# A change to a kernel

A Trainium2 kernel in raw Bass. Each change is traced through the code before it is run; then its result is given, and at the end why.

## The inputs

From the reference program:

~~~python
kernel_name = 'mk_gnn_preln_d2_gnn_r8_99d4df'
~~~

The reference program's inputs, by name, type and shape:

~~~text
x: float32 [6250, 256]
src: int32 [206250]
dst: int32 [206250]
edge_type_8: int32 [206250]
L0_gnn_weight: float32 [8, 256, 256]
L0_gnn_bias: float32 [256]
L1_gnn_W: float32 [256, 256]
L1_gnn_b: float32 [256]
~~~

## The kernel

This version passes the check below. Parts that the changes do not touch are left out, as marked.

~~~python
import concourse.bass as bass
from concourse import mybir
from contextlib import ExitStack
P = 128
LOT = 3
WIN = 16
HALF = 64
LOTS = 11
SUB = 8
SPAN = 4
PAIR = 2
PAD_DST = 30000.0
PAD_NEXT = 31000.0
FAR = 64.0
GROUP = 4
EARLY_GROUPS = 6
STAGED_GROUPS = 3
FIRST_BATCHES = 3
MOVE_SLOTS = 5
BATCH = 5
BATCHES = (5, 5, 5, 5, 5, 5, 5, 3, 2, 2, 2, 2, 1, 1, 2)
HALVES = 2
RING0 = 7
HOTS = 5
AHEAD = 4
LOT_BANKS = 2
LOTS_PER_BANK = 2
NHOT = 8
WRAP = 3
COUNT_BANK = 2
NCOUNT = 3
IOTA_BANK = 5
LEAD = 3
PARTS = ((0, 8), (1, 7), (2, 6), (3, 4, 5))
SEAM = 5
PACE = 3.85
FIRST_WIN = 13
NOUT = 4
LATE_TILE = 30
WIDE = 8
WIDEN_AHEAD = 2
class Dims:
    def __init__(self, n, e, d, rel):
        self.n, self.e, self.d, self.rel = n, e, d, rel
        self.nb = d // P
        self.cps = LOT * LOTS
        self.chunks = -(-e // P)
        self.segs = -(-self.chunks // self.cps)
        self.tiles = -(-(n + HALF) // P)
        self.kt = -(-(self.segs + 1) * LOTS // P)
        self.ncol = self.kt * P * LOT
# ... lines 52 to 55 left out
        self.groups = -(-self.tiles // GROUP)
        self.batches = len(BATCHES)
        ends = [sum(BATCHES[:b + 1]) for b in range(self.batches)]
        assert ends[-1] == self.tiles
        self.batch = [(e - m, e) for e, m in zip(ends, BATCHES)]
        self.group = [(GROUP * g, min(GROUP * (g + 1), self.tiles)) for g in range(self.groups)]
        self.last_rows = n - (P * (self.tiles - 1) - HALF)
def ahead(value):
    return not isinstance(value, int) or value > 0
def program(nc, x, src, dst, etype, w0, b0, w1, b1, out):
    f32, bf16, i32, i16 = mybir.dt.float32, mybir.dt.bfloat16, mybir.dt.int32, mybir.dt.int16
    ALU, ACT, AX = mybir.AluOpType, mybir.ActivationFunctionType, mybir.AxisListType
    D = Dims(x.shape[0], src.shape[0], x.shape[1], w0.shape[0])
    N, E, DF, R, NB, KT, T = D.n, D.e, D.d, D.rel, D.nb, D.kt, D.tiles
    DF3 = 3 * DF
    LIM = 2 * P - WIN
    table0 = nc.dram_tensor("table0", (T * P, DF), f32).ap()
    table1 = nc.dram_tensor("table1", (T * P, 2 * DF), f32).ap()
    table1_any = nc.dram_tensor("table1_any", (T * P, DF3), bf16).ap()
    x1_d = nc.dram_tensor("x1_d", (T * P, DF), f32).ap()
    ends_d = nc.dram_tensor("ends_d", (2, D.ncol + SPAN), f32).ap()
    records = nc.dram_tensor("records", (D.ncol * P + (SPAN + 1) * P, 2), i16).ap()
    offs_d = nc.dram_tensor("offs_d", (KT, P), i32).ap()
    whole = ExitStack()
    with whole:
        def sb(name, shape, dt, ctx=whole):
            return ctx.enter_context(nc.sbuf_tensor(name, shape, dt))
        def sem(name, ctx=whole):
            return ctx.enter_context(nc.semaphore(name))
# ... lines 85 to 89 left out
        LE = LOT * P
# ... lines 91 to 100 left out
        ps_slot = whole.enter_context(nc.psum_tensor("ps_slot", [P, 6, 512], f32))
        ps_proj = whole.enter_context(nc.psum_tensor("ps_proj", [P, 512], f32))
        ps_aux = whole.enter_context(nc.psum_tensor("ps_aux", [P, 512], f32))
        with ExitStack() as pro:
# ... lines 105 to 108 left out
            S = {k: sem("p_" + k) for k in names}
            BT = 5
            XL = [(a, min(a + BT, T)) for a in range(0, T, BT)]
            NX = len(XL)
            s_t0 = sem("p_t0")
            s_x = [sem(f"p_x_{i}") for i in range(len(XL))]
            er = [sb(f"er{i}", [P, KT, LE], i32, pro) for i in range(4)]
            rec = sb("rec", [P, KT, LE, 2], i16, pro)
# ... lines 117 to 121 left out
            KC = KT * LOT
# ... lines 123 to 148 left out
            FULLT = (N - HALF) // P
# ... lines 150 to 163 left out
                def compare_ends():
                    eng.wait_ge(S["ends"], 1)
                    eng.wait_ge(S["padf"], 1)
                    eng.dma_start(ends_d[:, D.ncol:D.ncol + SPAN], padf[:, :]).then_inc(S["endw"], 16)
                    for i in range(2):
                        eng.dma_start(ends_d[i, 0:D.ncol].rearrange("(k p q) -> p k q", p=P, q=LOT),
                                      ends[:, i, :].rearrange("p (k q) -> p k q", q=LOT)).then_inc(S["endw"], 16)
                    eng.wait_ge(S["endw"], 48)
                    for i, (r, o) in enumerate(((1, 0), (0, 1))):
                        eng.dma_start(near[:, i, :], ends_d[r, o:o + D.ncol].rearrange("(p c) -> p c", p=P)).then_inc(S["near"], 16)
                def window_starts():
                    eng.wait_ge(S["rel"], 1)
                    eng.dma_start(offs_d, relT[:, :]).then_inc(S["offw"], 16)
                    eng.wait_ge(S["offw"], 16)
                    row = offs_d.rearrange("(o k) p -> o (k p)", o=1)[:, 0:D.segs * LOTS].rearrange("o (s j) -> o s j", j=LOTS)
                    eng.dma_start(offr[:, :, 0:LOTS], row).then_inc(S["offrd"], 16)
# ... lines 180 to 206 left out
                def store_records():
                    eng.wait_ge(S["rec"], 2)
                    eng.dma_start(records[0:D.ncol * P, :].rearrange("(k p j) q -> p k (j q)", p=P, j=LE),
                                  rec[:, :, :, :].rearrange("p k j q -> p k (j q)")).then_inc(S["recw"], 16)
                    eng.dma_start(records[D.ncol * P:(D.ncol + SPAN + 1) * P, :].rearrange("(c e) q -> c (e q)", c=SPAN + 1), padr[:, :]).then_inc(S["recw"], 16)
                def root(li):
                    a, b = XL[li]
                    eng.wait_ge(S["agg"], li + 1)
                    eng.activation(rs[:, a:b], mv[:, a:b, 1], ACT.Sqrt, bias=eps[:, :]).then_inc(S["sd"], 1)
                def first(li):
                    eng.wait_ge(S["nbias"], li + 1)
                    a, b = XL[li]
                    for t in range(a, b):
                        last = eng.activation(xres[:, t, :], xres[:, t, :], ACT.Relu, scale=rs[:, t:t + 1], bias=nb[:, t:t + 1])
                    last.then_inc(S["h32"], 1)
                def copy_weights(r):
                    eng.wait_ge(S["wtp"], r + 1)
                    eng.activation(w0t[:, r, :, :].rearrange("p b o -> p (b o)"), ps_slot[:, (n_edge + r) % 6, 0:NB * DF], ACT.Copy).then_inc(S["wcp"], 1)
                def copy_keys(i):
                    eng.wait_ge(S["etp"], i + 1)
                    dest = (idxT[:, :], keyT[:, :])[i // KT]
                    k = i % KT
                    m = min(P, D.cols // LOT - k * P)
                    eng.activation(dest[:, k * LE:k * LE + m * LOT].rearrange("p (l q) -> p q l", q=LOT),
                                   ps_slot[:, i % 6, 0:LE].rearrange("p (q l) -> p q l", q=LOT)[:, :, 0:m], ACT.Copy).then_inc(S["acp"], 1)
# ... lines 232 to 287 left out
            def _(eng):
                seg_f, base, rel, orig = (small[:, i, :] for i in range(4))
                ne = [0]
                def step(ins):
                    ne[0] += 1
                    ins.then_inc(S["epse"], 1)
                    if ahead(ne[0]):
                        eng.wait_ge(S["epse"], ne[0])
# ... lines 296 to 308 left out
                def edge_offsets():
                    step(eng.tensor_reduce(base, ends[:, 0, :].rearrange("p (k q) -> p k q", q=LOT), AX.X, ALU.min))
                    step(eng.tensor_tensor(rel, base, orig, ALU.subtract))
                    step(eng.tensor_scalar(rel, rel, 0.0, float(LIM), ALU.max, ALU.min))
                    step(eng.tensor_tensor(base, rel, orig, ALU.add))
                def edge_keys():
                    bc = small[:, 1, :].unsqueeze(2).to_broadcast([P, KT, LE])
                    step(eng.tensor_tensor(ef[2][:, :, :], ef[3][:, :, :], bc, ALU.subtract))
                    step(eng.scalar_tensor_tensor(ef[1][:, :, :], er[2][:, :, :], float(WIN), ef[2][:, :, :], ALU.mult, ALU.add))
                def edge_sources():
                    eng.tensor_scalar(ef[0][:, :, :], er[1][:, :, :], float(HALF), None, ALU.add).then_inc(S["edge"], 1)
                def stats(li):
                    a, b = XL[li]
                    n_x = (a == 0) + (min(b, FULLT + 1) > max(a, 1)) + (b == T)
                    eng.wait_ge(s_x[li], 16 * n_x)
                    for t in range(a, b):
                        last = eng.bn_stats(st6[:, t, :], xres[:, t, :])
                    last.then_inc(S["stat"], 1)
                    eng.wait_ge(S["stat"], li + 1)
                    for t in range(a, b):
                        last = eng.bn_aggr(mv[:, t, :], st6[:, t, :])
                    last.then_inc(S["agg"], 1)
                def scales(li):
                    a, b = XL[li]
                    eng.wait_ge(S["sd"], li + 1)
                    eng.reciprocal(rs[:, a:b], rs[:, a:b]).then_inc(S["rstd"], 1)
                    eng.wait_ge(S["rstd"], li + 1)
                    eng.scalar_tensor_tensor(nb[:, a:b], mv[:, a:b, 0], -1.0, rs[:, a:b], ALU.mult, ALU.mult).then_inc(S["nbias"], 1)
                def chunks_below(first_i, end_i):
                    eng.wait_ge(S["wst"], 1)
                    for i in range(first_i, end_i, 2):
                        eng.tensor_scalar(below[:, i, :], wst[:, :], ends[:, 1, i:i + 1], None, ALU.is_gt).then_inc(S["below_odd"], 1)
                def copy_starts():
                    eng.wait_ge(S["etp"], n_edge)
                    eng.tensor_copy(relT[:, :], ps_slot[0:KT, (n_edge - 1) % 6, 0:P]).then_inc(S["ecp"], 1)
                    eng.wait_ge(S["ecp"], 1)
                    eng.memset(small[:, 5, 0:1], 0.0).then_inc(S["rel"], 1)
# ... lines 346 to 373 left out
                CHECK_PARTS = 11
# ... lines 375 to 451 left out
        def shared(layer):
            return dict(table=(table0, table1_any)[layer], table1=table1_any, out=out, idxT=idxT, ident=ident,
                        w0t=w0t, w1=w1, b1=b1, bias0=bias0, dinv=dinv, ps_slot=ps_slot, ps_proj=ps_proj,
                        ps_aux=ps_aux, x=x, src=src, dst=dst, etype=etype, x1_d=x1_d)
# ... lines 456 to 464 left out
def finishing(nc, D, layer, V, ctx, path):
    f32, bf16 = mybir.dt.float32, mybir.dt.bfloat16
    ALU, ACT = mybir.AluOpType, mybir.ActivationFunctionType
    first = layer == 0
    R = D.rel if first else 1
    NB, DF, DF3, T = D.nb, D.d, 3 * D.d, D.tiles
    xres, ps_proj, dinv = V.get("xres"), V["ps_proj"], V["dinv"]
    def sb(name, shape, dt):
        return ctx.enter_context(nc.sbuf_tensor(f"{name}_{path}{layer}", shape, dt))
    def sem(name):
        return ctx.enter_context(nc.semaphore(f"{path}{layer}_{name}"))
# ... lines 476 to 492 left out
    E = {k: sem("e_" + k) for k in ("stat", "agg", "cnt", "v2", "sd", "r2", "a", "ab", "h32", "hi", "r1",
                                    "mid", "lo", "st", "y", "z", "o", "self_mm", "deg", "xin")}
    def tile_io(eng, t, n=None):
# ... lines 496 to 531 left out
    def finish_dve(eng, t, n=None):
# ... lines 533 to 563 left out
    def scale(eng, t, n):
        eng.wait_ge(s_proj, n + 1)
        eng.scalar_tensor_tensor(y[:, :], ps_proj[:, 0:DF], dinv[:, bass.ds(t, 1)], V["bias1"][:, :],
                                 ALU.mult, ALU.add).then_inc(s_x1, 1)
    def leaky(eng, n):
        eng.wait_ge(s_x1, n + 1)
        eng.scalar_tensor_tensor(h32[:, :], y[:, :], 0.2, y[:, :], ALU.mult, ALU.max).then_inc(E["y"], 1)
    def residual(eng, n):
        eng.wait_ge(E["y"], n + 1)
        eng.wait_ge(E["xin"], 16 * (n + 1))
        if ahead(16 * n):
            eng.wait_ge(E["o"], 16 * n)
        eng.tensor_tensor(z[:, :], h32[:, :], x1[:, :], ALU.add).then_inc(E["z"], 1)
    def project(eng, t, part, act_share=True):
# ... lines 578 to 597 left out
def project_at(t):
    return (t + 1) * LOTS + (1 if t >= LATE_TILE else 3), (t + 1) * LOTS + (3 if t >= LATE_TILE else 7)
def chain_at(t):
    base = (t + 1) * LOTS + (5 if t >= LATE_TILE else 9)
    return base, base + 1, base + 2
class Plan:
    def __init__(self, D):
        self.nlot = D.segs * LOTS
# ... lines 606 to 629 left out
        stored = [chain_at(end - 1)[2] + (5 if end > LATE_TILE else 7) for _, end in D.batch]
        stored[-1] = self.nlot + SEAM
        self.units, self.stash, self.pieces = [], [], {}
# ... lines 633 to 636 left out
        while todo or half or n < self.tail:
# ... lines 638 to 643 left out
            while (half or todo) and pe + 1.2 <= limit and len(self.pieces.get(n, ())) < (2 if n < self.counts_end else 4):
                if n < self.counts_end and (n in self.pieces or n - 1 in self.pieces):
                    break
                if not half:
                    u = self.choose(D, n, todo, counted, stored)
                    if u is None:
                        break
                    if u[0] >= EARLY_GROUPS and self.moved is None:
                        raise ValueError("the sums of the first groups have not left")
                    todo.discard(u)
                    if not self.stash or self.stash[-1][0] != u[1]:
                        self.stash.append((u[1], n, len(self.units)))
                    self.units.append((u[0], u[1], u[0] not in started, len(self.stash) - 1))
                    started.add(u[0])
                self.pieces.setdefault(n, []).append((len(self.units) - 1, half))
                half = 1 - half
                pe += 0.1 + 0.45 * BATCHES[self.units[-1][1]]
                if not half and self.moved is None and len(self.units) == EARLY_GROUPS * FIRST_BATCHES:
                    self.moved, self.moved_slot = len(self.units), n + 2
            n += 1
        self.work = n
        self.first_slot, self.last_slot = {}, {}
        for m in sorted(self.pieces):
            for u, half in self.pieces[m]:
                self.first_slot.setdefault(u, m)
                self.last_slot[u] = m
        self.group_done = {g: max(i for i, u in enumerate(self.units) if u[0] == g) for g in range(D.groups)}
        ready = sorted((max(self.last_slot[self.group_done[g]] + 1, self.tail + 2), t)
                       for g, (a, end) in enumerate(D.group) for t in range(a, end))
        order = [u for n in sorted(self.pieces) for u in self.pieces[n]]
        early = sum(len(self.pieces[n]) for n in self.pieces if n < self.counts_end)
        self.bank = [0 if i < early else (i - early) % 4 for i in range(len(order))]
        self.before = [max([j for j in range(i) if self.bank[j] == self.bank[i]], default=None) for i in range(len(order))]
        self.fin, slot, here = {}, self.tail, 0
        self.order = [t for _, t in ready]
# ... lines 679 to 688 left out
    def place_widening(self, D):
        self.wide = [(u, t) for u, x in enumerate(self.units) for t in range(BATCHES[x[1]])]
        self.wide_first, self.used_first = [], []
        for u, x in enumerate(self.units):
            m = BATCHES[x[1]]
            self.wide_first.append(self.wide_first[-1] + BATCHES[self.units[u - 1][1]] if u else 0)
            self.used_first.append(self.used_first[-1] + BATCHES[self.units[u - 1][1]] - 1 if u else 0)
        self.widen = {}
        slot = 0
        for i, (u, t) in enumerate(self.wide):
            free = self.last_slot[self.wide[i - WIDE][0]] if i >= WIDE else 0
            slot = max(slot, free, self.first_slot[u] - WIDEN_AHEAD)
            self.widen.setdefault(slot, []).append(i)
    def place_counts(self):
        self.count_buf, self.count_before, self.count_turn = [], [], []
        last = {}
        turns = [0] * 5
        for u in range(len(self.units)):
            n = self.first_slot[u]
            allowed = 2 if n < self.counts_end + 4 else 3 if n < self.nlot + 4 else 5
            buf = min(range(allowed), key=lambda i: last.get(i, -1))
            self.count_buf.append(buf)
# ... lines 711 to 713 left out
            last[buf] = u
    def choose(self, D, n, todo, counted, stored):
        def fits(g, b):
            if self.moved is None:
                return g < EARLY_GROUPS and b < FIRST_BATCHES
            if EARLY_GROUPS <= g < 2 * EARLY_GROUPS:
                return n >= self.moved_slot + MOVE_SLOTS
            return n >= max(counted[-1], self.moved_slot + MOVE_SLOTS) + (MOVE_SLOTS if g < EARLY_GROUPS else 0)
        ready = [u for u in todo if n >= max(counted[u[0]], stored[u[1]]) and fits(*u)]
        if not ready:
            return None
        now = self.stash[-1][0] if self.stash else 0
        return min(ready, key=lambda u: (u[1] != now, u[1], u[0]))
def both_layers(nc, D, V):
    f32, bf16, i16, i32 = mybir.dt.float32, mybir.dt.bfloat16, mybir.dt.int16, mybir.dt.int32
    ALU, ACT, AX = mybir.AluOpType, mybir.ActivationFunctionType, mybir.AxisListType
    f32r = mybir.dt.float32r
    R, NB, DF, DF3, T, SEGS = D.rel, D.nb, D.d, 3 * D.d, D.tiles, D.segs
    DF2 = 2 * DF
    NQ = NB * R
    W = R * WIN
    LIM = 2 * P - WIN
    MW = T * PAIR
    NW = D.nw
    HW = P // HALVES
    HSUB = HW // SUB
    GC = GROUP * P
    PL = Plan(D)
# ... lines 742 to 744 left out
    sums_d = nc.dram_tensor("sums_d", (P, NB, EARLY_GROUPS * GC), f32).ap()
    degrees_d = nc.dram_tensor("degrees_d", (D.sets * P, SUB), f32).ap()
    u8 = mybir.dt.uint8
    counts_d = nc.dram_tensor("counts_d", (T * HALVES, P, T * HW), u8).ap()
    dense_bank = (ps_aux[:, :], ps_slot[:, COUNT_BANK + 3, :], ps_slot[:, COUNT_BANK + 2, :], ps_slot[:, COUNT_BANK + 1, :])
    close_bank = (ps_slot[:, 0, 0:DF], ps_slot[:, 1, 0:DF], ps_slot[:, 2, 0:DF], ps_proj[:, 0:DF])
    NCLOSE = len(close_bank)
    with ExitStack() as ctx:
        def sb(name, shape, dt):
            return ctx.enter_context(nc.sbuf_tensor(f"{name}_f", shape, dt))
        def sem(name):
            return ctx.enter_context(nc.semaphore(f"f_{name}"))
        acc = sb("acc", [P, NQ, (WRAP + 1) * P], f32)
        rows = sb("rows", [P, RING0 * LOT * DF], f32)
        rows0 = rows[:, :].rearrange("p (k c d) -> p k c d", c=LOT, d=DF)
        onehot = sb("onehot", [P, HOTS, LOT, W], f32)
# ... lines 761 to 769 left out
        LOOK = (SPAN + 1) * P
# ... lines 771 to 789 left out
        UNIT = GROUP * HALVES * BATCH * HW
# ... lines 791 to 795 left out
        HC = (EARLY_GROUPS - STAGED_GROUPS) * GC + T * P - 2 * EARLY_GROUPS * GC
# ... lines 797 to 800 left out
        OWN = 2 * NOUT + 8
# ... lines 802 to 818 left out
        s_b3 = sem("bias_moved")
        s_rows = [sem(f"rows{k}") for k in range(RING0)]
        s_gap = sem("gap")
        s_oh = sem("onehot")
        s_deg = sem("degrees")
        s_do = [sem(f"degrees_out{b}") for b in range(D.sets)]
        s_di = [sem(f"degrees_in{b}") for b in range(D.sets)]
        s_pe = sem("lot_summed")
        s_acc = sem("lot_added")
        s_ring = sem("acc_ring")
# ... lines 829 to 852 left out
        s_xt = [sem(f"xt{i}") for i in range(2)]
        s_st = [sem(f"stored{i}") for i in range(2)]
        E = {k: sem("e_" + k) for k in ("x0", "x1", "stat", "agg", "v2", "sd", "r2", "a", "ab", "h32", "hi", "lo")}
        s_zero = sem("zero")
# ... lines 857 to 862 left out
        def ring_ops(s):
            return sum((1 if r % WRAP == 0 else 0) * 2 + (1 if (r - 1) % WRAP else 0) for r in range(1, s))
        def ring_before(s):
            if s == 0:
                return 0
            return ring_ops(s) + (1 if s % WRAP == 0 else 0)
        def block_of(t):
            return (t % WRAP) * P
        FILLS = -(-LOTS // LOTS_PER_BANK)
        def fill_of(n):
            s, j = divmod(n, LOTS)
            return s * FILLS + j // LOTS_PER_BANK
        def lots_until(f):
            s, i = divmod(f, FILLS)
            return s * LOTS + min((i + 1) * LOTS_PER_BANK, LOTS)
        def lot_part(n):
            a = (n % LOTS) % LOTS_PER_BANK * NQ * WIN
            return ps_slot[:, fill_of(n) % LOT_BANKS, a:a + NQ * WIN]
        def look_of(t):
            return t * D.nw // P
        def parts_of(t):
            return 1 if t in (0, T - 1) else 2
        def counts_stored(g):
            end = D.group[g][1]
            parts = 16 * sum(parts_of(t) for t in range(end))
            return [(s_cw[i], parts) for i in range(2)] + [(s_co[i], 16 * end) for i in range(2)]
        def parts_stored(t):
            return [sum(16 if k >= D.batch[-1][0] else 32 for k in range(i, t + 1, 2)) for i in range(2)]
        def x_home(t):
            return xlast if t == T - 1 else xt[:, t % 2, :]
        def counts_of(u):
            g, b = PL.units[u][0:2]
            h = (D.group[g][1] - D.group[g][0]) * HALVES
            m = BATCHES[b] * HW
            return abufs[PL.count_buf[u]][:, 0:h * m].rearrange("p (h c) -> p h c", h=h)
        def wide_of(i, u):
            g = PL.units[u][0]
            return wide[:, i % WIDE, 0:(D.group[g][1] - D.group[g][0]) * P].bitcast(f32r)
        def count_bank(w):
            return ps_slot[:, COUNT_BANK + w % NCOUNT, :]
        def turned(b):
            return count_bank(PL.turn_win[b]).bitcast(bf16)
        def piece_no(u, half):
            return 2 * u + half
        def group_columns(g, moved):
            n = (D.group[g][1] - D.group[g][0]) * P
            if g >= 2 * EARLY_GROUPS:
                return sums_h, (g - EARLY_GROUPS - STAGED_GROUPS) * GC, n
            if g >= EARLY_GROUPS:
                return sums_e, (g - EARLY_GROUPS) * GC, n
            if not moved:
                return sums_e, g * GC, n
            if g >= STAGED_GROUPS:
                return sums_h, (g - STAGED_GROUPS) * GC, n
            return sums_l, g * GC, n
        LAST = len(PL.stash) - 1
        last_rows = rows[:, 0:BATCHES[-1] * DF2].rearrange("p (t d) -> p t d", d=DF2)
        def stash_of(k):
            return last_rows if k == LAST else stash[:, k % 2, :, :]
        def parts_home(t):
            a = D.batch[-1][0]
            return last_rows[:, t - a, :] if t >= a else hs[:, t % 2, :]
        def place(t):
            g, i = divmod(t, GROUP)
            home, a, _ = group_columns(g, True)
            return home, a + i * P
        def chain_slots(t):
            if t < T - 2:
                return chain_at(t)
            base = PL.nlot + 1 + 2 * (t - (T - 2))
            return base, base + 1, base + 2
        STAGE_A = {chain_slots(t)[0]: t for t in range(T)}
        STAGE_B = {chain_slots(t)[1]: t for t in range(T)}
        STAGE_C = {chain_slots(t)[2]: t for t in range(T)}
# ... lines 937 to 939 left out
        def _(eng):
            eng.iota(iota_m[:, :], [[int(FAR), PAIR], [1, T]], base=0, channel_multiplier=0,
                     allow_small_or_imprecise_dtypes=True).then_inc(s_iota, 1)
            def look(b):
                if b > 0:
                    eng.wait_ge(s_kw, 2 * b)
                eng.indirect_dma_start(recs[:, :], None, V["records"],
                                       bass.IndirectOffsetOnAxis(ap=V["firstx"][:, b:b + 1], axis=0)).then_inc(s_look[b % 2], 16)
            def fetch(b):
                eng.wait_ge(s_off, b + 1)
                for i in range(SPAN):
                    eng.indirect_dma_start(recs[:, i * 2 * P:(i + 1) * 2 * P], None, V["records"],
                                           bass.IndirectOffsetOnAxis(ap=record[:, i:i + 1], axis=0)).then_inc(s_rec, 16)
            for n in range(PL.nlot):
                if n in PL.look:
                    look(PL.look[n])
                if n in PL.fetch:
                    fetch(PL.fetch[n])
                k = n % RING0
                if n >= RING0:
                    eng.wait_ge(s_pe, n - RING0 + 1)
                for c in range(LOT):
                    eng.indirect_dma_start(rows0[:, k, c, :], None, V["table0"],
                                           bass.IndirectOffsetOnAxis(ap=idxT[:, n * LOT + c:n * LOT + c + 1], axis=0)).then_inc(s_rows[k], 16)
            for k in range(T):
                eng.wait_ge(s_lk, k + 1)
                eng.wait_ge(s_xi[k % NOUT], 16 * (k // NOUT + 1))
                if k >= NOUT:
                    eng.wait_ge(s_o[k % NOUT], 16 * (k // NOUT))
                eng.tensor_tensor(zz[:, k % NOUT, :], hh[:, k % 4, :], xin[:, k % NOUT, :], ALU.add).then_inc(s_z, 1)
        @block.sync
        def _(eng):
            def load_x(t):
                if t == T - 1:
                    eng.wait_ge(E["x0"], 2)
                elif t >= 2:
                    eng.wait_ge(s_st[t % 2], 32 * (t // 2))
                if t == 0:
                    eng.wait_ge(E["x0"], 1)
                    eng.dma_start(xt[HALF:P, 0, :], V["x"][0:HALF, :]).then_inc(s_xt[0], 16)
                elif t == T - 1:
                    eng.dma_start(xlast[0:D.last_rows, :], V["x"][D.n - D.last_rows:D.n, :]).then_inc(s_xt[t % 2], 16)
                else:
                    eng.dma_start(xt[:, t % 2, :], V["x"][t * P - HALF:(t + 1) * P - HALF, :]).then_inc(s_xt[t % 2], 16)
            def store(t):
                eng.wait_ge(E["hi"], t + 1)
                eng.wait_ge(E["lo"], t + 1)
                if t < D.batch[-1][0]:
                    eng.dma_start(table1[t * P:(t + 1) * P, :], hs[:, t % 2, :]).then_inc(s_st[t % 2], 16)
                eng.dma_start(x1_d[t * P:(t + 1) * P, :], x_home(t)).then_inc(s_st[t % 2], 16)
            def load_stash(k):
                b, slot, u = PL.stash[k]
                a, end = D.batch[b]
                if k == LAST:
                    return
                if k >= 2:
                    eng.wait_ge(s_dn, piece_no(PL.stash[k - 1][2], 0))
                for i in range(2):
                    eng.wait_ge(s_st[i], parts_stored(end - 1)[i])
                eng.dma_start(stash[:, k % 2, 0:end - a, :], table1[a * P:end * P, :].rearrange("(t p) d -> p t d", p=P)).then_inc(s_hsin[k % 2], 16)
            def load_counts(u):
                g, b = PL.units[u][0:2]
                before = PL.count_before[u]
                if before is not None:
                    eng.wait_ge(s_wide, PL.wide_first[before] + BATCHES[PL.units[before][1]])
                elif PL.count_buf[u] == 2:
                    eng.wait_ge(s_cnt, D.nsub)
# ... lines 1007 to 1009 left out
                for done, value in counts_stored(g):
                    eng.wait_ge(done, value)
                (h, h_end), (a, end) = D.group[g], D.batch[b]
                eng.dma_start(counts_of(u), counts_d[h * HALVES:h_end * HALVES, :, a * HW:end * HW].rearrange("h p c -> p h c")).then_inc(s_ab[PL.count_buf[u]], 16)
            def move_away():
                eng.wait_ge(s_da, piece_no(PL.moved, 0))
                eng.dma_start(sums_d, sums_e[:, :, :]).then_inc(s_away, 16)
            def move_back():
                eng.wait_ge(s_away, 16)
                for done, value in counts_stored(D.groups - 1):
                    eng.wait_ge(done, value)
                eng.dma_start(sums_l, sums_d[:, :, 0:STAGED_GROUPS * GC]).then_inc(s_back, 16)
                eng.wait_ge(s_cnt, D.nsub)
                eng.dma_start(sums_h[:, :, 0:(EARLY_GROUPS - STAGED_GROUPS) * GC], sums_d[:, :, STAGED_GROUPS * GC:EARLY_GROUPS * GC]).then_inc(s_back, 16)
            def load_second():
                eng.wait_ge(s_proj, T)
                eng.wait_ge(s_ring, ring_ops(SEGS))
                eng.dma_start(w1s, V["w1"].rearrange("(b p) o -> p b o", p=P)).then_inc(s_w1, 16)
                eng.dma_start(bias1, V["b1"].rearrange("(o d) -> o d", o=1).to_broadcast([P, DF])).then_inc(s_w1, 16)
            def load_x1(k):
                t = PL.order[k]
                if k >= NOUT:
                    eng.wait_ge(s_z, k - NOUT + 1)
                else:
                    eng.wait_ge(s_proj, T)
                    eng.wait_ge(s_ring, ring_ops(SEGS))
                for i in range(2):
                    eng.wait_ge(s_st[i], parts_stored(t)[i])
                eng.dma_start(xin[:, k % NOUT, :], x1_d[t * P:(t + 1) * P, :]).then_inc(s_xi[k % NOUT], 16)
            def windows_of(b):
                return min(P, D.nsub - b * P), b * (P // D.nw)
            def degrees_out(b):
                m = windows_of(b)[0]
                eng.wait_ge(s_deg, b + 1)
                eng.dma_start(degrees_d[b * P:b * P + m, :], degrees[0:m, b % 2, :]).then_inc(s_do[b], 16)
            def degrees_in(b):
                m, t = windows_of(b)
                eng.wait_ge(s_do[b], 16)
                with nc.allow_non_contiguous_dma(reason="a thousand degrees change from windows to partitions"):
                    eng.dma_start(dinv[:, t:t + m // D.nw],
                                  degrees_d[b * P:b * P + m, :].rearrange("(t w) s -> (w s) t", w=D.nw)).then_inc(s_di[b], 16)
            def put_out(k):
                t = PL.order[k]
                eng.wait_ge(s_z, k + 1)
                if t == 0:
                    eng.dma_start(V["out"][0:HALF, :], zz[HALF:P, k % NOUT, :]).then_inc(s_o[k % NOUT], 16)
                elif t == T - 1:
                    eng.dma_start(V["out"][D.n - D.last_rows:D.n, :], zz[0:D.last_rows, k % NOUT, :]).then_inc(s_o[k % NOUT], 16)
                else:
                    eng.dma_start(V["out"][t * P - HALF:(t + 1) * P - HALF, :], zz[:, k % NOUT, :]).then_inc(s_o[k % NOUT], 16)
            eng.wait_ge(s_bp, 5)
            eng.dma_start(bias3[:, :], bias_w).then_inc(s_b3, 16)
            loaded_u, loaded_k, stored = 0, 0, 0
            for n in range(PL.slots + 4):
                if n < PL.nlot and n % LOTS == (5 if n >= 2 * LOTS else 0):
                    load_x(n // LOTS)
                if n == PL.nlot - 1:
                    load_x(T - 1)
                if n in PL.degree_out:
                    degrees_out(PL.degree_out[n])
                if n in PL.degree_in:
                    degrees_in(PL.degree_in[n])
                if n - 1 in STAGE_C:
                    store(STAGE_C[n - 1])
                    stored = STAGE_C[n - 1] + 1
                while loaded_u < len(PL.units) and PL.first_slot[loaded_u] <= n + 4 and D.batch[PL.units[loaded_u][1]][1] <= stored:
                    k = PL.units[loaded_u][3]
                    if k == loaded_k:
                        load_stash(k)
                        loaded_k += 1
                    load_counts(loaded_u)
                    loaded_u += 1
                if n == PL.moved_slot:
                    move_away()
                if n == PL.counts_end:
                    move_back()
                if n == PL.tail - 2:
                    load_second()
                for k in PL.fin.get(n + 1, ()):
                    if k >= NOUT:
                        put_out(k - NOUT)
                    load_x1(k)
            for k in range(T - NOUT, T):
                put_out(k)
            for i in range(NOUT):
                eng.wait_ge(s_o[i], 16 * ((T + NOUT - 1 - i) // NOUT))
        @block.scalar
        def _(eng):
            def wrap(s):
                eng.wait_ge(s_acc, s * LOTS)
                eng.activation(acc[:, :, 0:P], acc[:, :, WRAP * P:(WRAP + 1) * P], ACT.Copy).then_inc(s_ring, 1)
            def clear(a, done):
                eng.activation(acc[:, :, a:a + P], ident[:, :].unsqueeze(1).to_broadcast([P, NQ, P]), ACT.Copy, scale=0.0).then_inc(done, 1)
            def clear_tile(t):
                eng.wait_ge(s_proj, t + 1)
                clear(block_of(t), s_ring)
            def evacuate(w):
                h = w // HSUB
                if w % HSUB == 0 and h >= 2:
                    eng.wait_ge(s_cw[h % 2], 16 * sum(parts_of(t) for t in range(h // HALVES)))
                    eng.wait_ge(s_own, h - 1)
                eng.wait_ge(s_cnt, w + 1)
                eng.activation(staging[:, h % 2, :, (w % HSUB) * SUB:(w % HSUB + 1) * SUB],
                               count_bank(w)[:, 0:SPAN * MW].rearrange("p (d t) -> p t d", t=T), ACT.Copy).then_inc(s_ev, 1)
            def copy_keys(b):
                if b >= 2:
                    eng.wait_ge(s_hot, P * (b - 1))
                eng.wait_ge(s_tp, b + 1)
                keys, lows = (turned(b)[:, i * SPAN * P:(i + 1) * SPAN * P].rearrange("p (s w) -> p s w", s=SPAN) for i in range(2))
                eng.activation(key_e[:, b % 2, :, :, :].rearrange("p w s q -> p s w q"),
                               keys.unsqueeze(3).to_broadcast([P, SPAN, P, 2]), ACT.Copy).then_inc(s_ke, 1)
                eng.activation(lo_e[:, b % 2, :, :].rearrange("p w s -> p s w"), lows, ACT.Copy).then_inc(s_ke, 1)
            def own_columns(h):
                t = h // HALVES
                return t * HW, (t + 1) * HW
            def store_others(h):
                a, b = own_columns(h)
                flat = staging[:, h % 2, :, :].rearrange("p t w -> p (t w)")
                eng.wait_ge(s_ev, (h + 1) * HSUB)
                if a > 0:
                    eng.dma_start(counts_d[h, :, 0:a], flat[:, 0:a]).then_inc(s_cw[h % 2], 16)
                if b < T * HW:
                    eng.dma_start(counts_d[h, :, b:T * HW], flat[:, b:T * HW]).then_inc(s_cw[h % 2], 16)
            def store_own(h):
                a, b = own_columns(h)
                eng.wait_ge(s_own, h + 1)
                eng.dma_start(counts_d[h, :, a:b], own[:, h % 2, :]).then_inc(s_co[h % 2], 16)
            def stage_a(t):
                eng.wait_ge(E["v2"], t + 1)
                eng.activation(r2[:, :], v2[:, :], ACT.Sqrt).then_inc(E["sd"], 1)
            def stage_b(t):
                eng.wait_ge(E["ab"], t + 1)
                if t >= 2:
                    eng.wait_ge(s_st[t % 2], 32 * (t // 2))
                eng.activation(hs[:, t % 2, DF:DF2], x_home(t), ACT.Relu, scale=ab[:, 0:1], bias=ab[:, 1:2]).then_inc(E["h32"], 1)
                eng.wait_ge(E["h32"], t + 1)
                eng.activation(parts_home(t)[:, 0:DF].bitcast(f32r), hs[:, t % 2, DF:DF2], ACT.Copy).then_inc(E["hi"], 1)
            def widen(i):
                u, t = PL.wide[i]
                if i >= WIDE:
                    v, q = PL.wide[i - WIDE]
                    if q == BATCHES[PL.units[v][1]] - 1:
                        eng.wait_ge(s_dn, piece_no(v, 1) + 1)
                    else:
                        eng.wait_ge(s_used, PL.used_first[v] + q + 1)
                eng.wait_ge(s_ab[PL.count_buf[u]], 16 * PL.count_turn[u])
                counts = counts_of(u)[:, :, t * HW:(t + 1) * HW]
                eng.activation(wide_of(i, u).rearrange("p (h c) -> p h c", c=HW), counts, ACT.Copy).then_inc(s_wide, 1)
            def build_gap(n):
                if n >= 2:
                    eng.wait_ge(s_oh, n - 1)
                for c in range(LOT):
                    last = eng.activation(gap[:, n % 2, c, :], iota[:, :], ACT.Abs, scale=-1.0, bias=V["key"][:, n * LOT + c:n * LOT + c + 1])
                last.then_inc(s_gap, 1)
            def build_onehot(n):
                eng.wait_ge(s_gap, n + 1)
                if n >= HOTS:
                    eng.wait_ge(s_pe, n - HOTS + 1)
                eng.activation(onehot[:, n % HOTS, :, :], gap[:, n % 2, :, :], ACT.Relu, scale=-1.0, bias=1.0).then_inc(s_oh, 1)
            def copy_numbers():
                eng.wait_ge(s_nt, 1)
                eng.activation(number_rows[:, 0:SPAN * P], turned_numbers[:, 0:SPAN * P], ACT.Copy).then_inc(s_nr, 1)
                eng.activation(number_rows[0:MW, SPAN * P:(SPAN + 1) * P], turned_numbers[0:MW, SPAN * P:(SPAN + 1) * P], ACT.Copy).then_inc(s_nr, 1)
            build_gap(0)
            for n in range(AHEAD):
                build_gap(n + 1)
                build_onehot(n)
# ... lines 1177 to 1179 left out
            for n in range(PL.slots):
                if n + AHEAD < PL.nlot:
                    if n + AHEAD + 1 < PL.nlot:
                        build_gap(n + AHEAD + 1)
                    build_onehot(n + AHEAD)
# ... lines 1185 to 1191 left out
                s, j = divmod(n, LOTS)
                if n < PL.nlot and s > 0:
                    if j == 0 and s % WRAP == 0:
                        wrap(s)
                    if j == 2 and s % WRAP == 0:
                        eng.wait_ge(s_ring, ring_before(s))
                        clear(WRAP * P, s_ring)
                    if j == 10 and (s - 1) % WRAP:
                        clear_tile(s - 1)
                if n in STAGE_A:
# ... lines 1202 to 1210 left out
        def _(eng):
            def values(a, most, why):
                return nc.values_load_multi_w_load_instructions(
                    a, engines=(mybir.EngineType.DVE,), min_val=0, max_val=most, skip_runtime_bounds_check_because=why)[1]
            def starts(s):
                return values(V["offr"][0:1, s, 0:LOTS], LIM, "the window starts are clamped to 0..LIM when they are computed")
            def accumulate(n, off):
                s, j = divmod(n, LOTS)
                eng.wait_ge(s_pe, lots_until(fill_of(n)))
                if n > 0:
                    eng.wait_ge(s_acc, n)
                if n == 0:
                    eng.wait_ge(s_zero, 2)
                if n == LOTS:
                    eng.wait_ge(s_zero, WRAP + 1)
                if j == 0 and s > 0:
                    eng.wait_ge(s_ring, ring_before(s))
                a = block_of(s)
# ... lines 1229 to 1231 left out
            def stage_a(t):
                eng.wait_ge(s_proj, t + 1)
                eng.wait_ge(s_xt[t % 2], 16 * (t // 2 + 1))
                eng.tensor_tensor(x_home(t), ps_proj[:, 0:DF], x_home(t), ALU.add).then_inc(E["x1"], 1)
                eng.wait_ge(E["x1"], t + 1)
                eng.bn_stats(st6[:, :], x_home(t)).then_inc(E["stat"], 1)
                eng.wait_ge(s_di[look_of(t)], 16)
                eng.wait_ge(E["stat"], t + 1)
                eng.tensor_scalar(v2[:, 1:2], dinv[:, t:t + 1], 1.0, None, ALU.add)
                eng.bn_aggr(mv[:, :], st6[:, :]).then_inc(E["agg"], 1)
                eng.wait_ge(E["agg"], t + 1)
                eng.tensor_scalar(v2[:, 0:1], mv[:, 1:2], 1e-5, None, ALU.add).then_inc(E["v2"], 1)
            def stage_b(t):
                eng.wait_ge(E["sd"], t + 1)
                eng.reciprocal(r2[:, :], r2[:, :]).then_inc(E["r2"], 1)
                eng.wait_ge(E["r2"], t + 1)
                eng.tensor_scalar(dinv[:, t:t + 1], r2[:, 1:2], 1.0, None, ALU.mult)
                eng.tensor_tensor(ab[:, 0:1], r2[:, 0:1], r2[:, 1:2], ALU.mult).then_inc(E["a"], 1)
                eng.wait_ge(E["a"], t + 1)
                eng.scalar_tensor_tensor(ab[:, 1:2], mv[:, 0:1], -1.0, ab[:, 0:1], ALU.mult, ALU.mult).then_inc(E["ab"], 1)
            def stage_c(t):
                eng.wait_ge(E["hi"], t + 1)
                eng.tensor_tensor(parts_home(t)[:, DF:DF2].bitcast(f32r), hs[:, t % 2, DF:DF2], parts_home(t)[:, 0:DF], ALU.subtract).then_inc(E["lo"], 1)
            def offsets(b, step):
# ... lines 1256 to 1260 left out
                found = recs[:, :].rearrange("p (e q) -> p e q", q=2)[:, :, 0]
                done = 2 * (b * (SUB + 1) + sum(len(part) for part in PARTS[:step]))
                for v in PARTS[step]:
                    if done > 0:
# ... lines 1265 to 1269 left out
                    done += 2
                if step == len(PARTS) - 1:
                    eng.wait_ge(s_less, done)
                    eng.tensor_scalar(record[:, :], n_less[:, 0:SUB].rearrange("p (i q) -> p i q", q=PAIR)[:, :, 0],
# ... lines 1274 to 1290 left out
            def build_hot(w):
                b, k = divmod(w, P)
                eng.wait_ge(s_ke, 2 * (b + 1))
                if w >= NHOT:
                    eng.wait_ge(s_cnt, w - NHOT + 1)
                if w == 0:
                    eng.wait_ge(s_np, 1)
                eng.tensor_tensor(hot_m[:, w % NHOT, :, :].rearrange("p s (m q) -> p s m q", q=2),
                                  m_numbers.rearrange("p (m q) -> p m q", q=2).unsqueeze(1).to_broadcast([P, SPAN, MW // 2, 2]),
                                  key_e[:, b % 2, k, :, :].unsqueeze(2).to_broadcast([P, SPAN, MW // 2, 2]), ALU.is_equal)
                eng.tensor_tensor(hot_lo[:, w % NHOT, :, :], lo_numbers,
                                  lo_e[:, b % 2, k, :].unsqueeze(1).to_broadcast([P, P, SPAN]), ALU.is_equal).then_inc(s_hot, 1)
            def add_own(h):
                eng.wait_ge(s_ev, (h + 1) * HSUB)
                if h >= 2:
                    eng.wait_ge(s_co[h % 2], 16 * (h // 2))
                t, d = h // HALVES, (h % HALVES) * HW
                eng.tensor_tensor(own[:, h % 2, :], staging[:, h % 2, t, :], identb[:, d:d + HW], ALU.add).then_inc(s_own, 1)
            def add_dense(u, half):
                i = piece_no(u, half)
                first = PL.units[u][2]
                g = PL.units[u][0]
                home, a, n = group_columns(g, u >= PL.moved)
                eng.wait_ge(s_dn, i + 1)
                if first and EARLY_GROUPS <= g < 2 * EARLY_GROUPS:
                    eng.wait_ge(s_away, 16)
                if first and g >= 2 * EARLY_GROUPS:
                    eng.wait_ge(s_cnt, D.nsub)
                if u >= PL.moved and g < EARLY_GROUPS:
                    eng.wait_ge(s_back, 32)
                if i >= 2:
# ... lines 1322 to 1353 left out
            for n in range(PL.slots):
                ended = n - 1
                if 0 <= ended < PL.nlot and ended + 1 == lots_until(fill_of(ended)):
                    for lot in range(lots_added, ended + 1):
                        s, j = divmod(lot, LOTS)
# ... lines 1359 to 1385 left out
        def _(eng):
            def sum_lot(n):
                o = lot_part(n)
                k = n % RING0
                eng.wait_ge(s_rows[k], 16 * LOT * (n // RING0 + 1))
                eng.wait_ge(s_oh, n + 1)
                f = fill_of(n)
                if f >= LOT_BANKS:
                    eng.wait_ge(s_acc, lots_until(f - LOT_BANKS))
                for b in range(NB):
                    for c in range(LOT):
                        last = eng.matmul(o[:, b * W:(b + 1) * W], rows0[:, k, c, b * P:(b + 1) * P], onehot[:, n % HOTS, c, :],
                                          start=(c == 0), stop=(c == LOT - 1))
                last.then_inc(s_pe, 1)
            def project(t, part):
                a = block_of(t)
# ... lines 1402 to 1407 left out
                for r in range(part * R // 2, (part + 1) * R // 2):
                    for b in range(NB):
                        last = eng.matmul(ps_proj[:, 0:DF], acc[:, b * R + r, a:a + P], V["w0t"][:, r, b, :], start=False,
                                          stop=(r == R - 1 and b == NB - 1))
                if part == 1:
                    last.then_inc(s_proj, 1)
            def count(w):
                eng.wait_ge(s_hot, w + 1)
                if w >= NCOUNT:
                    eng.wait_ge(s_ev, w - NCOUNT + 1)
                if w in turn_of:
                    eng.wait_ge(s_ke, 2 * (turn_of[w] + 1))
                o = count_bank(w)
                for j in range(SPAN):
                    last = eng.matmul(o[:, j * MW:(j + 1) * MW], hot_lo[:, w % NHOT, :, j], hot_m[:, w % NHOT, j, :], start=True, stop=True)
                last.then_inc(s_cnt, 1)
            def turn_keys(b):
                eng.wait_ge(s_kw, 2 * (b + 1))
                if PL.turn_win[b] >= NCOUNT:
                    eng.wait_ge(s_ev, PL.turn_win[b] - NCOUNT + 1)
                for k, of in enumerate((key_w, lo_w)):
                    for i in range(SPAN):
                        last = eng.transpose(turned(b)[:, (k * SPAN + i) * P:(k * SPAN + i + 1) * P], of[:, i, :], identb[:, :])
                last.then_inc(s_tp, 1)
            def dense(u, half):
                g, b, first, k = PL.units[u]
                i = piece_no(u, half)
                m = BATCHES[b]
                o = dense_bank[PL.bank[i]][:, 0:(D.group[g][1] - D.group[g][0]) * P]
                if half == 0 and k == LAST:
                    eng.wait_ge(E["lo"], T)
                elif half == 0:
# ... lines 1440 to 1444 left out
                for t in range(m):
# ... lines 1446 to 1448 left out
                    for p in range(2):
                        last = eng.matmul(o, stash_of(k)[:, t, p * DF + half * P:p * DF + (half + 1) * P].bitcast(f32r), wide_of(w, u),
                                          start=(t == 0 and p == 0), stop=(t == m - 1 and p == 1))
                    if half == 1 and t < m - 1:
                        last.then_inc(s_used, 1)
                last.then_inc(s_dn, 1)
            def project1(k):
# ... lines 1456 to 1460 left out
                else:
                    eng.wait_ge(s_acc, PL.nlot)
                    eng.wait_ge(E["x1"], T)
                    eng.wait_ge(s_w1, 32)
# ... lines 1465 to 1468 left out
            def turn_numbers():
                for i in range(SPAN):
                    eng.transpose(turned_numbers[:, i * P:(i + 1) * P], iota4[:, i * (P // SPAN):(i + 1) * (P // SPAN), :].rearrange("p l s -> p (l s)"), identb[:, :])
                eng.wait_ge(s_iota, 1)
                eng.transpose(turned_numbers[0:MW, SPAN * P:(SPAN + 1) * P], iota_m[:, :], identb[:, :]).then_inc(s_nt, 1)
                eng.wait_ge(s_nr, 2)
                for i in range(SPAN):
                    eng.transpose(numbers[:, i * P:(i + 1) * P], number_rows[:, i * P:(i + 1) * P], identb[:, :])
                eng.transpose(m_numbers, number_rows[0:MW, SPAN * P:(SPAN + 1) * P], identb[0:MW, 0:MW]).then_inc(s_np, 1)
# ... lines 1478 to 1495 left out
def aggregate_any(nc, D, layer, V):
    f32, bf16, i32 = mybir.dt.float32, mybir.dt.bfloat16, mybir.dt.int32
    ALU, AX = mybir.AluOpType, mybir.AxisListType
    first = layer == 0
    R = D.rel if first else 1
    NB, DF, DF3, T, E_, CH = D.nb, D.d, 3 * D.d, D.tiles, D.e, D.chunks
    SW = DF + 4
    NROW = T * P * R
    idxT, ps_slot, ps_aux, dinv, ident = (V[k] for k in ("idxT", "ps_slot", "ps_aux", "dinv", "ident"))
    sums = nc.dram_tensor(f"sums{layer}", (NROW, SW), f32).ap()
    dst_p = nc.dram_tensor(f"dst_p{layer}", (CH * P,), i32).ap()
    typ_p = nc.dram_tensor(f"typ_p{layer}", (CH * P,), i32).ap()
    pad = CH * P - E_
    with ExitStack() as ctx:
        def sb(name, shape, dt):
            return ctx.enter_context(nc.sbuf_tensor(f"{name}_a{layer}", shape, dt))
        def sem(name):
            return ctx.enter_context(nc.semaphore(f"a{layer}_{name}"))
# ... lines 1514 to 1517 left out
        F = finishing(nc, D, layer, dict(V, xres=xres, onef=onef, w1s=w1s, bias1=bias1), ctx, "g")
# ... lines 1519 to 1537 left out
        SETUP, STEPS = 4, 11 if first else 10
        def chunks(body, eng):
            body(0)
            with eng.Fori(1, CH) as c:
                body(c)
        def tiles(body, eng):
            body(0)
            with eng.Fori(1, T - 1) as t:
                body(t)
            body(T - 1)
# ... lines 1548 to 1597 left out
                def body(c):
                    if not isinstance(c, int) or c > 0:
                        if ahead(64 * c):
                            eng.wait_ge(s_ld, 64 * c)
                        eng.wait_ge(s_new, c)
                        eng.sem_inc(F["s_mark"][1], 1)
                    for a, row, col in ((dst_p, drow, dcol), (typ_p, trow, tcol)):
                        part = a[bass.ds(c * P, P)]
                        eng.dma_start(row[:, :], part.rearrange("(o p) -> o p", o=1).to_broadcast([P, P])).then_inc(s_ld, 16)
                        eng.dma_start(col[:, :], part.rearrange("(p o) -> p o", o=1)).then_inc(s_ld, 16)
# ... lines 1608 to 1612 left out
                def step(ins, at=0):
                    n[0] += 1
                    ins.then_inc(s_ch, 1)
                    if ahead(at + n[0]):
                        eng.wait_ge(s_ch, at + n[0])
# ... lines 1618 to 1660 left out
            def _(eng):
                def body(c):
                    eng.wait_ge(s_vals, c + 1)
                    eng.matmul(ps_aux[:, 0:SW], same[:, :], vals[:, :], start=True, stop=True).then_inc(s_mm, 1)
                chunks(body, eng)
# ... lines 1666 to 1668 left out
                def body(t):
                    eng.wait_ge(s_free, t + 1)
                    eng.sem_inc(F["s_mark"][1], 1)
                    eng.dma_start(big[:, :, :].rearrange("p r w -> p (r w)"),
                                  sums[bass.ds(t * (P * R), P * R), :].rearrange("(p r) w -> p (r w)", r=R)).then_inc(s_big, 16)
                    if not first:
                        eng.dma_start(hs[:, :], V["table"][bass.ds(t * P, P), :]).then_inc(s_self, 16)
                    F["tile_io"](eng, t)
# ... lines 1677 to 1681 left out
            def _(eng):
                def body(t):
                    if ahead(CH + 1 + t):
                        eng.wait_ge(s_new, CH + 1 + t)
                    for i in range(R * NB):
                        r, b = divmod(i, NB)
                        last = eng.transpose(ps_slot[:, i // 4, (i % 4) * P:(i % 4 + 1) * P], big[:, r, b * P:(b + 1) * P], ident[:, :])
                    last.then_inc(s_tp, 1)
                    for part in range(2):
                        F["project"](eng, t, part, act_share=False)
                tiles(body, eng)
            @block.scalar
            def _(eng):
                tiles(lambda t: F["finish_act"](eng, t), eng)
# ... lines 1696 to 1721 left out
_INS = ['x', 'src', 'dst', 'edge_type_8', 'L0_gnn_weight', 'L0_gnn_bias', 'L1_gnn_W', 'L1_gnn_b']
def kernel(**inputs):
# ... lines 1724 to 1729 left out
    for name in _INS:
        a = _np.ascontiguousarray(inputs[name])
        arrays[f"in_{name}_dram"] = a
        args.append(nc.dram_tensor(f"in_{name}_dram", a.shape, _mybir.dt.from_np(a.dtype), kind="ExternalInput").ap())
    shape = tuple(inputs['x'].shape)
    args.append(nc.dram_tensor("out_0_dram", shape, _mybir.dt.float32, kind="ExternalOutput").ap())
# ... lines 1736 to 1739 left out
~~~

## The check

Each version is built for the chip and then run in the instruction-level simulator with its race detector on. The run must end, and the outputs must be finite and agree with the reference within bounds. A version can fail by a data race, a semaphore race, a deadlock, NaN or inf, wrong values, a read of memory that it has not written, or a refusal by the build. The simulator fills memory that was never written with NaN and refuses most reads of bytes that still belong to an earlier tile.

## Change 1, to the kernel above

~~~diff
--- before.py
+++ after.py
@@ -18,7 +18,7 @@
 FIRST_BATCHES = 3
 MOVE_SLOTS = 5
 BATCH = 5
-BATCHES = (5, 5, 5, 5, 5, 5, 5, 3, 2, 2, 2, 2, 1, 1, 2)
+BATCHES = (5, 5, 5, 5, 5, 5, 5, 3, 2, 2, 2, 2, 1, 3)
 HALVES = 2
 RING0 = 7
 HOTS = 5
@@ -1143,6 +1143,8 @@
                     eng.wait_ge(s_st[t % 2], 32 * (t // 2))
                 eng.activation(hs[:, t % 2, DF:DF2], x_home(t), ACT.Relu, scale=ab[:, 0:1], bias=ab[:, 1:2]).then_inc(E["h32"], 1)
                 eng.wait_ge(E["h32"], t + 1)
+                if D.batch[-1][0] <= t < T - 2:
+                    eng.wait_ge(s_pe, (PL.nlot - 1) // RING0 * RING0 + 1)
                 eng.activation(parts_home(t)[:, 0:DF].bitcast(f32r), hs[:, t % 2, DF:DF2], ACT.Copy).then_inc(E["hi"], 1)
             def widen(i):
                 u, t = PL.wide[i]
~~~

### Trace

1. The diff, hunk by hunk.
   - `BATCHES` loses its tail `1, 1, 2` and gets `1, 3`. This alters `D.batch`, `D.batches`, `D.batch[-1][0]`, `last_rows`, `parts_home`, `parts_stored`, the guard in `store`, and the `Plan` tables.
   - `stage_b` on the scalar engine gets a wait on `s_pe` for tiles from `D.batch[-1][0]` to T-3, before the write of `parts_home(t)[:, 0:DF]`.

2. Sums. The old tuple gives 35 + 3 + 8 + 1 + 1 + 2 = 50 and the new one 35 + 3 + 8 + 1 + 3 = 50. `assert ends[-1] == self.tiles` passes and T = 50. `D.batch[-1]` moves from (48, 50) to (47, 50), and there are 14 batches. No batch exceeds `BATCH = 5`, so unit sizes stay in bounds.

3. `last_rows = rows[:, 0:BATCHES[-1] * DF2]` grows from 4·DF to 6·DF columns. `rows` has RING0·LOT·DF = 21·DF, so it fits with no new space. A ring slot is 3·DF wide: tile 47 takes [0, 2DF) in slot 0, tile 48 [2DF, 4DF) in slots 0 and 1, tile 49 [4DF, 6DF) in slot 1.

4. Does tile 47 overwrite gathered rows still in use? It is below T-2 = 48, so `chain_at(47)` gives base 48·11 + 5 = 533, with stage B at 534. Segment s fills the blocks of tiles s and s+1, which points to 49 segments and nlot = 539. Then `(PL.nlot - 1) // RING0 * RING0 + 1` = 532 + 1 = 533. Lot 532 is the last with n % 7 == 0, and `last.then_inc(s_pe, 1)` reaches 533 when its matmuls end. The Trainium skill's TensorE page states that matmuls complete in program order, so earlier readers of slot 0 are finished too. The gather into slot 0 for lot 532 precedes those matmuls through `s_rows`. Lots 533 to 538 use slots 1 to 6. Closed by the added wait.

5. Can the added wait itself block for ever? The scalar loop issues `build_onehot(n + AHEAD)` before the stages, so by slot 534 one-hots through lot 538 are issued. Lot 532 is fill 290 and needs `lots_until(288)` = 530 accumulated, which the DVE issues by slot 530, before its tile 47 stages. Gpsimd's gather for 532 needs `s_pe` >= 526. No cycle appears there; part of `accumulate` is left out.

6. Tiles 48 and 49 touch slots 0 and 1 after nlot. Their `stage_b` follows `E["ab"]`, which follows `s_proj` for tile 48 or 49. The middle of `project` is left out, so its exact wait stays unread. Tile 48's use of slot 1 is as in the old layout; tile 49 now lies further into slot 1, whose last lot is 533.

7. Next, the stores. `store(t)` issues `table1[...] <- hs` only `if t < D.batch[-1][0]`, then always stores `x1_d`; each adds 16 to `s_st[t % 2]`. Tile 47 formerly passed the guard (47 < 48) and added 32. Now 47 < 47 is false, so it adds 16.
   - `parts_stored` uses the same boundary (`16 if k >= D.batch[-1][0] else 32`), so its readers `load_stash` and `load_x1` agree with the new count.

8. Who still assumes 32 per tile? `load_x` has `eng.wait_ge(s_st[t % 2], 32 * (t // 2))`, but the last tile takes the `E["x0"]` branch. For t = 48 it wants `s_st[0]` >= 768; tiles 0, 2, ..., 46 are 24 tiles at 32, which is 768. Met.

9. `stage_b` has the same formula for every t >= 2, without an exception for T-1.
   - t = 2: `s_st[0]` >= 32, from tile 0. Met.
   - t = 47: `s_st[1]` >= 32·23 = 736; tiles 1, 3, ..., 45 are 23 tiles at 32 = 736. Met.
   - t = 48: 768, met as in step 8.
   - t = 49: `s_st[1]` >= 32·24 = 768. Tiles 1 to 45 give 736 and tile 47 gives 16, a total of 752.

10. Can another increment supply the missing 16? The next odd tile's store is `store(49)`, which waits `E["hi"]` >= 50. That increment is issued by `stage_b(49)`, after the unmet wait on the same scalar queue. The visible increments of `s_st` are the two in `store`; `load_x` increments `s_xt`. Under the old tuple tile 47 gave 32 and the total was exactly 768. So the scalar engine waits for 768 while sync waits for `E["hi"]` = 50: a cycle.

11. Remaining places. `load_stash` returns for `LAST`, and `dense` waits `E["lo"]` >= T there, which also never comes. `load_counts` is partly left out and changes nothing in this cycle. The `Plan` search runs at build; a raise there cannot be shown from the printed lines.

12. Weighing. The new ring write is covered by the added wait. The scalar wait in `stage_b(49)` is short by 16 on every schedule, because its count still assumes two stores for tile 47. The forecast is a hang near the end of the first layer, with `s_st[1]` standing at 752 of 768.

Verdict before the run: it deadlocks (chance of passing: 3 in 100).

### Result

The version deadlocked.

~~~text
DeadlockException: Deadlock detected!
simulate(): machine quiescent with 7 timeline(s) still parked — deadlock:
  Core 0: ACT waits for SP, SP waits for ACT.
  The program has branches, so an instruction said to be still to come may never run.
  Core 0: ACT is stuck at I-16704 (Activation, kernel.py:1159): f_counts_in3 (Sem205) is 0 and must be >= 16. SP I-7930 (DMACopy, kernel.py:1013) would add 16, but comes 5 instructions after I-7922, where SP is stuck; 2 more instructions would add to it.
  Core 0: SP is stuck at I-7922 (EventSemaphore, just before kernel.py:989): f_e_hi (Sem230) is 49 and must be >= 50. ACT I-16715 (Activation, kernel.py:1148) would add 1, but comes 7 instructions after I-16704, where ACT is stuck.
  Core 0: PE is stuck at I-43129 (EventSemaphore, just before kernel.py:1452): f_e_lo (Sem231) is 49 and must be >= 50. DVE I-28493 (TensorTensor, kernel.py:1256) would add 1, but DVE is stuck at it.
  Core 0: DVE is stuck at I-28493 (TensorTensor, kernel.py:1256): f_e_hi (Sem230) is 49 and must be >= 50. ACT I-16715 (Activation, kernel.py:1148) would add 1, but comes 7 instructions after I-16704, where ACT is stuck.
  Core 0: PL is stuck at I-6253 (EventSemaphore, just before kernel.py:969): f_leaky (Sem235) is 0 and must be >= 1. DVE I-28524 (TensorScalarPtr, kernel.py:1342) would add 1, but comes 16 instructions after I-28493, where DVE is stuck; 49 more instructions would add to it.
~~~

## Trying a fix

ACT is stuck in `widen`: `f_counts_in3` is 0, needs 16. SP would load those counts only after `store(49)`, whose `E["hi"]` wait reads 49 of 50; `stage_b(49)` lies behind ACT's wait. Taking nlot = 539, the last batch may start at `nlot + SEAM` = 544 and `WIDEN_AHEAD` puts its widening at 542, before `stage_b(49)` at 543. Likely the old single-tile batch 13 kept its units busy past that; the new `BATCHES` removes it. A repair can plan this widening after stage B; delaying `stored[-1]` by `WIDEN_AHEAD` also keeps its dense work behind stage C. Steps 9 and 10 found another fault, still hidden: `stage_b(49)` wants 768 on `s_st[1]`, which holds 752. `parts_stored(t - 2)` gives the right count; `load_x` never asks beyond tile 46.

~~~diff
--- before.py
+++ after.py
@@ -629,5 +629,5 @@
         self.project = {n: (t, part) for t in range(D.tiles - 2) for part, n in enumerate(project_at(t))}
         stored = [chain_at(end - 1)[2] + (5 if end > LATE_TILE else 7) for _, end in D.batch]
-        stored[-1] = self.nlot + SEAM
+        stored[-1] = self.nlot + SEAM + WIDEN_AHEAD
         self.units, self.stash, self.pieces = [], [], {}
         todo = {(g, b) for g in range(D.groups) for b in range(D.batches)}
@@ -1141,5 +1141,5 @@
                 eng.wait_ge(E["ab"], t + 1)
                 if t >= 2:
-                    eng.wait_ge(s_st[t % 2], 32 * (t // 2))
+                    eng.wait_ge(s_st[t % 2], parts_stored(t - 2)[t % 2])
                 eng.activation(hs[:, t % 2, DF:DF2], x_home(t), ACT.Relu, scale=ab[:, 0:1], bias=ab[:, 1:2]).then_inc(E["h32"], 1)
                 eng.wait_ge(E["h32"], t + 1)
~~~

Last-batch units start at slot 546 or later, so their widening is at 544 or later, after `stage_b(49)` at 543. That stage now waits for 23·32 + 16 = 752, which `store(47)` completes after `E["lo"]` reaches 48, so `hs` is still guarded. No space is added. The risk is the replanned schedule: left-out parts of `Plan` and of the engine loops could assume another slot or buffer order at the tail. Chance of passing: 77 in 100.

The patched version passed the check.

The run passes with both hunks, so the circular wait and the short count are gone together; neither hunk was run alone, nor the patched version on a chip. It is a cure: the last batch's widening is planned behind stage B. A floor in `place_widening` might serve instead, but it was not run, and it would leave the dense work of the last batch at its earlier slot. The part played by the old batch 13 was a guess at left-out `Plan` lines.

## Why change 1 failed

The rule is that a wait on an in-order queue must not need something that lies later on the same queue, by way of another queue. It comes from the gate `D.batch[PL.units[loaded_u][1]][1] <= stored` on SP, while `stored[-1]` and `WIDEN_AHEAD` place the widening on the scalar queue.

The gate also stood in the original kernel. What protected it there was likely the order of `choose`, which stays with the batch in hand and otherwise takes the earliest ready one; the planner is partly left out.

The second rule is that a wait's total must count what each tile really adds: a tile of the last batch adds 16, not 32.

A chip would hang too (not run): by the code, each wait needs the other queue to advance, and the Trainium skill's page on debugging hangs lists unsatisfiable waits as a cause.

The trace in hindsight. The predicted deadlock came, but by another cause first: steps 9 and 10 found a real deficit, which the scalar queue had not yet reached.
Step 10's "So the scalar engine waits for 768" is false of this run: it waits for counts in `widen`. Step 12 names the same wrong wait as the place of the hang.
Step 11's "`load_counts` is partly left out and changes nothing in this cycle" is false for the cycle that occurred: its printed DMA is what the scalar engine awaits, and the gate around it is printed.
Step 6's "Tile 48's use of slot 1 is as in the old layout" is false: the old tile 48 had [0, 2DF), slot 0 alone.
`f_e_hi` at 49 shows that tile 47's added wait was met, which closes step 5's doubt. Step 6 rested on left-out lines of `project`; the patched version passed with that placement.

To carry over. When a change redraws batches in a statically planned kernel, recheck on each in-order queue that work moved earlier does not wait for anything that another queue gates behind this queue's later work, besides recounting semaphore totals.
